# A change to a kernel

A Trainium2 kernel in raw Bass. Each change is traced through the code before it is run; then its result is given, and at the end why.

## The inputs

From the reference program:

~~~python
kernel_name = 'mk_gnn_preln_d2_gnn_r8_310ea3'
~~~

The reference program's inputs, by name, type and shape:

~~~text
x: float32 [6250, 64]
src: int32 [206250]
dst: int32 [206250]
L0_gnn_W1: float32 [64, 128]
L0_gnn_b1: float32 [128]
L0_gnn_W2: float32 [128, 128]
L0_gnn_b2: float32 [128]
L0_gnn_W3: float32 [128, 128]
L0_gnn_b3: float32 [128]
L0_gnn_W4: float32 [128, 64]
L0_gnn_b4: float32 [64]
L1_gnn_WM1: float32 [64, 128]
L1_gnn_bM1: float32 [128]
L1_gnn_WM2: float32 [128, 128]
L1_gnn_bM2: float32 [128]
L1_gnn_WM3: float32 [128, 64]
L1_gnn_bM3: float32 [64]
L1_gnn_WU1: float32 [128, 128]
L1_gnn_bU1: float32 [128]
L1_gnn_WU2: float32 [128, 128]
L1_gnn_bU2: float32 [128]
L1_gnn_WU3: float32 [128, 64]
L1_gnn_bU3: float32 [64]
~~~

## The kernel

This version passes the check below. Parts that the changes do not touch are left out, as marked.

~~~python
import numpy as np
import concourse.bass as bass
from concourse import mybir
from contextlib import ExitStack
FP32 = mybir.dt.float32
BF16 = mybir.dt.bfloat16
I32 = mybir.dt.int32
ALU = mybir.AluOpType
ACT = mybir.ActivationFunctionType
AX = mybir.AxisListType
P = 128
N = 6250
E = 206250
F = 64
H = 128
NW = -(-N // P)
NWP = -(-NW // 4) * 4
NB4 = NWP // 4
NT = -(-E // (P * P))
NCH = -(-E // P)
J = -(-(E // NW) // P) + 3
COLS = NT * P + 40
XM = J - 1
MAIN_X = 1
MAIN = NW + MAIN_X
# ... lines 26 to 32 left out
GMAX = NW * -(-NCH // J) + 3
# ... lines 34 to 42 left out
    def sb(self, name, shape, dt=FP32):
        return self.ctx.enter_context(self.nc.sbuf_tensor(f"{self.tag}_{name}", shape, dt))
    def ps(self, name, shape, dt=FP32):
        return self.ctx.enter_context(self.nc.psum_tensor(f"{self.tag}_{name}", shape, dt))
    def sem(self, name):
        self.sems.append(self.ctx.enter_context(self.nc.semaphore(f"{self.tag}_{name}")))
        return self.sems[-1]
# ... lines 50 to 55 left out
                def _(pool):
                    for s in self.sems:
                        pool.sem_clear(s)
# ... lines 59 to 61 left out
def sort_edges(nc, tag, src, dst, dram, row, left, load_rest):
    with ExitStack() as ctx:
        def sb(name, shape, dt):
            return ctx.enter_context(nc.sbuf_tensor(name, shape, dt))
        key = sb("key", [P, COLS], FP32)
        tile_of = sb("tile_of", [P, COLS], BF16)
        low = sb("low", [P, 2, COLS], BF16)
# ... lines 69 to 84 left out
        with Phase(nc, "columns") as ph:
# ... lines 86 to 105 left out
            pt = [ph.ps(f"pt{i}", [P, 4, P]) for i in range(4)]
            pe_ends = ph.ps("pe_ends", [NW, 2, P])
            pe_tot = ph.ps("pe_tot", [P, 1])
            loaded = ph.sem("edges_loaded")
            padded = ph.sem("padding_set")
# ... lines 111 to 117 stand in the diff
            table_out = ph.sem("table_written")
            table_in = ph.sem("table_read")
            table_done = ph.sem("table_ready")
            full = E // P
            in_last = full - (NT - 1) * P
            rest = E - full * P
            with nc.Block() as block:
# ... lines 125 to 147 left out
                def _(pool):
                    nc.gpsimd.memset(drow[:, NT - 1, :], FAR).then_inc(padded, 1)
                    nc.gpsimd.memset(srow[:, NT - 1, :], 0).then_inc(padded, 1)
                    kw = dict(allow_small_or_imprecise_dtypes=True)
                    nc.gpsimd.iota(free[:, :], [[1, P]], 0, 0, **kw).then_inc(consts, 1)
                    nc.gpsimd.iota(part[:, :], [[0, 1]], 0, 1, **kw).then_inc(consts, 1)
                    nc.gpsimd.iota(window_no[:, :], [[1, NW]], 0, 0, **kw).then_inc(consts, 1)
                    nc.gpsimd.iota(minus64w[:, :], [[-64, NW]], 0, 0, **kw).then_inc(consts, 1)
                    nc.gpsimd.iota(cid1[:, :], [[P, NT]], 1, 1, **kw).then_inc(consts, 1)
                    nc.gpsimd.iota(wgrid[:, :, :], [[1, NW], [0, NT]], 0, 0, **kw).then_inc(consts, 1)
                    nc.gpsimd.iota(steps[:, :], [[J, NCH // J + 1]], 0, 0, **kw).then_inc(consts, 1)
# ... lines 159 to 162 left out
                    nc.gpsimd.memset(low[:, :, NT * P:COLS], 0.0).then_inc(consts, 1)
# ... lines 164 to 168 left out
                    nc.gpsimd.iota(grid_r[:, :], [[1, SLOTS - MAIN]], MAIN_X + 1, 0, **kw).then_inc(grids, 1)
                @block.vector
                def _(dve):
# ... lines 172 to 196 left out
                    wide = [P, NW, NT]
                    v.tensor_tensor(hit[:, 0, :, :], dmax[:, None, :].broadcast_to(wide), wgrid[:, :, :], ALU.is_ge)
                    link(v.tensor_tensor(hit[:, 1, :, :], dmin[:, None, :].broadcast_to(wide), wgrid[:, :, :], ALU.is_le))
                    link(v.tensor_scalar(dmax[:, :], cid1[:, :], float(-1 - NT * P), None, ALU.add))
                    v.tensor_tensor(hit[:, 0, :, :], hit[:, 0, :, :], dmax[:, None, :].broadcast_to(wide), ALU.mult)
                    link(v.tensor_tensor(hit[:, 1, :, :], hit[:, 1, :, :], cid1[:, None, :].broadcast_to(wide), ALU.mult))
# ... lines 203 to 215 stand in the diff
                    link(v.tensor_scalar(span[:, 0:1], span[:, 0:1], float(NT * P), None, ALU.add))
                    link(v.tensor_tensor(span[:, 2:3], span[:, 1:2], span[:, 0:1], ALU.subtract))
                    link(v.tensor_scalar(stepped[:, :], steps[:, :], span[:, 2:3], None, ALU.is_lt))
# ... lines 219 to 225 left out
                    link(v.tensor_scalar(pairs_i[:, 1:2], pairs_i[:, 0:1], 1, None, ALU.logical_shift_right))
                    link(v.tensor_copy(pairs_f[:, 0:1], pairs_i[:, 1:2]))
# ... lines 228 to 239 stand in the diff
                    pe.wait_ge(step, ENDS_DONE)
                    for k in range(2):
                        nc.tensor.transpose(pe_ends[:, k, :], ends[:, k, :], ident[:, :]).then_inc(ends_turned, 1)
                    pe.wait_ge(counted, 1)
                    nc.tensor.matmul(pe_tot[:, :], onesf[:, :], span[:, 3:4], start=True, stop=True).then_inc(summed, 1)
        ph = sort_phase
        sb = ph.sb
        def pair(name, shape, dt):
            return [ph.sb(f"{name}{i}", shape, dt) for i in range(2)]
# ... lines 249 to 284 left out
        sem = ph.sem
# ... lines 286 to 326 left out
        with nc.Block() as block:
            @block.scalar
            def _(act):
# ... lines 330 to 332 left out
                def stage_key_of(col, w):
                    m = value("number", 1, GMAX)
                    act.wait_ge(bucketed, m)
                    nc.scalar.activation(stage_key[:, bass.ds((m + 1) & 1, 1), :].rearrange("p o j -> p (o j)"),
                                         key[:, bass.ds(col, J)], ACT.Identity,
                                         bias=minus64w[:, bass.ds(w, 1)]).then_inc(key_staged, 1)
                def stage_rest(m, col, w):
# ... lines 340 to 346 left out
                    nc.scalar.activation(stage_low[:, bass.ds(b, 1), :, :].rearrange("p o k j -> p (o k) j"), low[:, :, bass.ds(col, J)],
                                         ACT.Identity).then_inc(staged, 1)
                    act.wait_ge(bucketed, m + 2)
                    act.wait_ge(cargoed, m)
                    nc.scalar.activation(bucket_kept[:, bass.ds(b, 1), :, :].rearrange("p o a j -> p (o a j)"),
                                         bucket[:, bass.ds(b, 1), :, :].rearrange("p o a j -> p (o a j)"),
                                         ACT.Identity).then_inc(bucket_copied, 1)
# ... lines 354 to 376 left out
            def _(pool):
                pool.sem_inc(stage_free_pool, 2)
                pool.sem_inc(cargoed, 2)
# ... lines 380 to 390 left out
                def cargo_of(g, b, before, behind):
                    pool.wait_ge(rare_ready, g + 1)
                    pool.sem_inc(passed, 1)
                    rare = pool.value_load(meta[b][0:1, 1:2], min_val=0, max_val=RARE_BLOCKS)
                    pool.sem_inc(rare_seen, 1)
                    pool.wait_ge(extra_ready, g + 1)
                    pool.wait_ge(permuted, g + 1)
                    pool.sem_inc(passed, 1)
# ... lines 399 to 401 left out
                    with pool.If(rare > 0):
# ... lines 403 to 405 left out
                        pool.sem_inc(passed, 1)
# ... lines 407 to 412 left out
                    for k in range(2):
                        last = nc.gpsimd.tensor_tensor(cargo[b][:, k, NW:MAIN, :], extra[b][:, :, :],
                                                       stage_low[:, b, k, None, :].broadcast_to([P, MAIN_X, J]), ALU.mult)
                    last.then_inc(stage_free_pool, 1)
# ... lines 417 to 420 left out
                    for k in range(2):
                        last = nc.gpsimd.tensor_tensor(cargo[b][:, k, 0:NW, :], bucket_kept[:, b, :, :],
                                                       low_main[b][:, k, None, :].broadcast_to([P, NW, J]), ALU.mult)
                    last.then_inc(cargoed, 1)
# ... lines 425 to 427 left out
            def _(dve):
                v = nc.vector
                dve.sem_inc(stage_free_dve, 2)
                dve.sem_inc(bucketed, 2)
                dve.sem_inc(sorted_out, 2)
# ... lines 433 to 441 left out
                def to_bucket(g, b):
# ... lines 443 to 446 left out
                    v.tensor_tensor(bucket[:, b, :, :], grid_a[:, :, :],
                                    stage_key[:, b, None, :].broadcast_to([P, NW, J]), ALU.is_equal).then_inc(bucketed, 1)
                def place_rows(g, b):
                    dve.wait_ge(permuted, g + 1)
                    v.tensor_tensor(place[b][:, :, :], grid_k[:, :, :],
                                    row_of[b][:, None, :].broadcast_to([P, P, J]), ALU.is_equal).then_inc(placed, 1)
# ... lines 453 to 505 left out
                def rows_and_slots(g, b, waited):
# ... lines 507 to 530 left out
                    v.tensor_tensor(low_main[b][:, :, :], stage_low[:, b, :, :],
                                    is_main[:, None, :].broadcast_to([P, 2, J]), ALU.mult).then_inc(main_ready, 1)
# ... lines 533 to 539 left out
                    v.tensor_tensor(extra[b][:, :, :], grid_x[:, :, :],
                                    xslot[b][:, None, :].broadcast_to([P, MAIN_X, J]), ALU.is_equal).then_inc(extra_ready, 1)
                    dve.sem_inc(passed, 1)
# ... lines 543 to 566 left out
                v.tensor_scalar(left_f[:, 1:2], row[0:1, 2 * NW + 2:2 * NW + 3], float(KEPT), None, ALU.is_gt).then_inc(lanes, 1)
# ... lines 568 to 570 left out
            def _(pe):
                def base(g, b):
                    pe.wait_ge(bucketed, g + 3)
                    if not (isinstance(g, int) and g < 2):
                        pe.wait_ge(resets_set, g - 1)
                    for j in range(J):
                        nc.tensor.matmul(ps_base[b][:, :], tri[:, :], bucket[:, b, :, j],
                                         start=(j == 0), stop=(j == J - 1))
                    for j in range(J):
                        last = nc.tensor.matmul(ps_cnt[b][:, :], ones[:, :], bucket[:, b, :, j],
                                                start=(j == 0), stop=(j == J - 1))
                    last.then_inc(based, 1)
                def permute(g, b):
# ... lines 584 to 587 left out
                    for j in range(J):
                        last = nc.tensor.matmul(ps_sorted[b][:, :, :], place[b][:, :, j], cargo[b][:, :, :, j],
                                                start=(j == 0), stop=(j == J - 1))
                    last.then_inc(permuted, 1)
                def group(g, b, before, behind):
                    pe.wait_ge(picked_ready, g + 1)
                    pe.wait_ge(picked_by_pool, g + 1)
                    for i in range(NW // 7):
# ... lines 596 to 605 stand in the diff
                n = over_groups(pe, group)
                permute(n * 2 - 1, 1)
            @block.sync
            def _(sp):
                def store_columns(g, b):
                    sp.wait_ge(sorted_out, g + 3)
                    sp.dma_start(dram["main"][bass.ds(g, 1), :, :].rearrange("o p (k s) -> (o p) k s", k=2),
                                 sorted_sb[b][:, :, 0:MAIN]).then_inc(stored[b], 16)
                    sp.dma_start(dram["rare"][bass.ds(g, 1), :, :].rearrange("o p (k s) -> (o p) k s", k=2),
                                 sorted_sb[b][:, :, MAIN:SLOTS]).then_inc(rare_stored[b], 16)
                def store(g, b, before, behind):
# ... lines 617 to 621 left out
                for b in range(2):
                    sp.sem_inc(stored[b], 16)
                    sp.sem_inc(rare_stored[b], 16)
# ... lines 625 to 631 left out
                sp.sem_inc(passed, 1)
def known_pairs(eng, row):
    return eng.value_load(row[0:1, 2 * NW + 1:2 * NW + 2], min_val=NW // 2 - 2, max_val=KEPT // 2 - 2) + 2
def over_pairs(eng, row, body):
    n = known_pairs(eng, row)
    for b in range(2):
        body(b, b)
    with eng.Fori(1, n) as i:
        for b in range(2):
            body(i * 2 + b, b)
    return n
def aggregate(nc, tag, dram, row, parts, width, acc, build):
# ... lines 644 to 652 stand in the diff
        xtiles = [ph.sb(f"xtiles{i}", [P, MAIN_X, 3 * width], BF16) for i in range(2)]
        total = [ph.sb(f"total{i}", [P, width]) for i in range(2)]
        ps_out = [ph.ps(f"ps_out{i}", [P, 3, width]) for i in range(2)]
        meta_in = [ph.sem(f"meta_in{i}") for i in range(2)]
        meta_seen = ph.sem("meta_seen")
# ... lines 658 to 660 left out
        added = ph.sem("added")
        if build:
            grid4 = ph.sb("grid4", [P, P, 4], BF16)
# ... lines 664 to 669 stand in the diff
            cnt_ready = ph.sem("cnt_ready")
            cnt_copied = ph.sem("cnt_copied")
            kept = [ph.sem(f"kept{i}") for i in range(2)]
# ... lines 673 to 675 left out
        def at_start(g, upto):
            return isinstance(g, int) and g < upto
        def slot(k):
            return k % RING if k < B - 1 else RING
        def earlier(g, k):
            if k == B - 1:
                return g * B
# ... lines 683 to 688 stand in the diff
            return parts[:, c, :, :] if c < NW else xtiles[b][:, c - NW, :]
        with nc.Block() as block:
# ... lines 691 to 703 stand in the diff
                        if not at_start(g, 2):
                            if p < PIECES - 1:
                                sp.wait_ge(piece_used, (g - 2) * (PIECES - 1) + p + 1)
                            else:
                                sp.wait_ge(group_out, g - 1)
                        sp.dma_start(cnts[b][:, cs, :].rearrange("p c d -> p (c d)"),
                                     dram["counts"][bass.ds(g, 1), :, cs.start * P:cs.stop * P].rearrange("o p k -> (o p) k")
                                     ).then_inc(piece_in[b][p], 16)
                def both(g, b):
                    load_counts(g, b)
                    load(g, b)
                over_pairs(sp, row, load if build else both)
# ... lines 716 to 723 stand in the diff
                    a = [pool.value_load(metas[b][0:1, NW + x, 0:1], min_val=0, max_val=NW - 1) for x in range(MAIN_X)]
                    if not at_start(g, 2):
                        pool.wait_ge(group_out, g - 1)
                    for x in range(MAIN_X):
                        last = nc.gpsimd.tensor_copy(
# ... lines 729 to 735 stand in the diff
                wreg = dve.alloc_register(f"{tag}_window")
                def load_window(g, b):
# ... lines 738 to 771 stand in the diff
            @block.tensor
            def _(pe):
                def use(g, b, k):
                    if build:
                        pe.wait_ge(cnt_copied, g * B + k + 1)
                    elif k % PIECE == 0:
                        pe.wait_ge(piece_in[b][k // PIECE], (g - b) * 8 + 16)
                    if k == 0 and not at_start(g, 2):
                        pe.wait_ge(added, g - 1)
                    if k == B - 1:
                        pe.wait_ge(tiles_ready, g + 1)
                    for c in columns(k):
                        last = nc.tensor.matmul(ps_out[b][:, :, :], cnts[b][:, c, :], tile(b, c),
                                                start=(c == 0), stop=(c == MAIN - 1))
                    if k == B - 1:
                        last.then_inc(group_out, 1)
                    elif not build and k % PIECE == PIECE - 1:
# ... lines 789 to 800 stand in the diff
                        elif not at_start(g, 1):
                            use(g - 1, 1 - b, B - LAG + k)
                def use_all(g, b):
                    for k in range(B):
                        use(g, b, k)
                if build:
                    n = over_pairs(pe, row, count_and_use)
                    for k in range(B - LAG, B):
# ... lines 809 to 811 left out
            if build:
                @block.scalar
                def _(act):
                    def copy_counts(g, b):
                        if not at_start(g, 2):
                            act.wait_ge(group_out, g - 1)
                            act.wait_ge(kept[b], (g - b) * 8)
                        for k in range(B):
                            act.wait_ge(cnt_ready, g * B + k + 1)
                            c = columns(k)
                            nc.scalar.activation(cnts[b][:, c.start:c.stop, :], ps_cnts[slot(k)][:, 0:len(c), :],
                                                 ACT.Identity).then_inc(cnt_copied, 1)
                        act.wait_ge(cnt_copied, g * B + B)
                        act.dma_start(dram["counts"][bass.ds(g, 1), :, :].rearrange("o p k -> (o p) k"),
                                      cnts[b][:, :, :].rearrange("p c d -> p (c d)")).then_inc(kept[b], 16)
                    n = over_pairs(act, row, copy_counts)
                    for b in range(2):
                        act.wait_ge(kept[b], n * 16)
                    act.sem_inc(meta_seen, 1)
def aggregate_rest(nc, tag, dram, row, left, parts, width, acc):
    with Phase(nc, tag) as ph:
        meta = ph.sb("meta", [1, P, 4], I32)
        grid4 = ph.sb("grid4", [P, P, 4], BF16)
        cols = ph.sb("cols", [P, 2, SLOTS], BF16)
        hot = ph.sb("hot", [P, 2, P, 4], BF16)
        cnts = ph.sb("cnts", [P, 4, P], BF16)
        total = ph.sb("total", [P, width])
        ps_cnts = ph.ps("ps_cnts", [P, 4, P])
        ps_out = ph.ps("ps_out", [P, 3, width])
        grid_ready = ph.sem("grid_ready")
# ... lines 842 to 844 left out
        hot_ready = ph.sem("hot_ready")
        cnt_ready = ph.sem("cnt_ready")
# ... lines 847 to 850 left out
        seen = {e: ph.sem(f"{e}_seen") for e in ("sp", "dve", "act", "pe")}
        def over_rest(eng, name, of_group, of_block):
# ... lines 853 to 857 left out
            any_left = eng.value_load(left[0:1, 0:1], min_val=0, max_val=1)
            def groups(lo, hi, first_column, main_blocks):
                with eng.Fori(lo, hi) as g:
                    if name == "sp":
                        for s in seen.values():
                            eng.wait_ge(s, g + 1)
                        eng.dma_start(meta[:, :, :].rearrange("o p k -> o (p k)"),
                                      dram["meta"][bass.ds(g, 1), :, :].rearrange("o p k -> o (p k)")).then_inc(meta_in, 16)
                    eng.wait_ge(meta_in, g * 16 + 16)
                    eng.sem_inc(passed, 1)
# ... lines 868 to 874 left out
                    eng.sem_inc(seen[name], 1)
            with eng.If(any_left > 0):
                n = known_pairs(eng, row)
                groups(0, n * 2, MAIN, 0)
                more = eng.value_load(row[0:1, 2 * NW + 2:2 * NW + 3], min_val=0, max_val=GMAX)
                with eng.If(more > KEPT):
                    groups(KEPT, more, 0, MAIN_BLOCKS)
# ... lines 882 to 889 stand in the diff
            @block.sync
            def _(sp):
                def load_columns(g, number, m):
                    sp.wait_ge(added, m)
                    sp.dma_start(cols[:, :, 0:MAIN],
                                 dram["main"][bass.ds(g, 1), :, :].rearrange("o p (k s) -> (o p) k s", k=2)).then_inc(cols_in, 16)
                    sp.dma_start(cols[:, :, MAIN:SLOTS],
                                 dram["rare"][bass.ds(g, 1), :, :].rearrange("o p (k s) -> (o p) k s", k=2)).then_inc(cols_in, 16)
                over_rest(sp, "sp", load_columns, lambda column, m: None)
            @block.vector
            def _(dve):
# ... lines 901 to 909 stand in the diff
                    w = dve.snap(wreg, min_val=0, max_val=NW - 1)
                    v.tensor_tensor(hot[:, :, :, :], grid4[:, None, :, :].broadcast_to([P, 2, P, 4]),
                                    cols[:, :, None, bass.ds(column, 4)].broadcast_to([P, 2, P, 4]),
                                    ALU.is_equal).then_inc(hot_ready, 1)
                    dve.wait_ge(block_out, m)
                    v.tensor_reduce(total[:, :], ps_out[:, :, :].rearrange("p t f -> p f t"), AX.X,
                                    ALU.add).then_inc(totalled, 1)
                    dve.wait_ge(totalled, m)
                    to = acc[:, bass.ds(w, 1), :].rearrange("p o f -> p (o f)")
                    v.tensor_tensor(to, to, total[:, :], ALU.add).then_inc(added, 1)
                    dve.wait_ge(added, m + 1)
                    dve.sem_inc(passed, 1)
                over_rest(dve, "dve", start, add_block)
            @block.scalar
            def _(act):
                def copy_counts(column, m):
                    act.wait_ge(cnt_ready, m)
                    nc.scalar.activation(cnts[:, :, :], ps_cnts[:, :, :], ACT.Identity).then_inc(cnt_copied, 1)
                over_rest(act, "act", lambda g, number, m: None, copy_counts)
            @block.tensor
            def _(pe):
                def use(column, m):
                    pe.wait_ge(hot_ready, m)
                    for c in range(4):
                        last = nc.tensor.matmul(ps_cnts[:, c, :], hot[:, 0, :, c], hot[:, 1, :, c], start=True, stop=True)
                    last.then_inc(cnt_ready, 1)
                    tiles = []
                    for c in range(4):
                        a = pe.value_load(meta[0:1, bass.ds(column + c, 1), 0:1].rearrange("o s k -> o (s k)"),
                                          min_val=0, max_val=NW - 1)
                        tiles.append(parts[:, bass.ds(a, 1), :, :].rearrange("p o t f -> p (o t) f"))
                    pe.wait_ge(cnt_copied, m)
                    for c in range(4):
# ... lines 943 to 954 stand in the diff
        self.first, self.rest, self.second, self.third = (
            ph.sem(n) for n in ("part0_ready", "rest_ready", "part1_ready", "part2_ready"))
    def part0(self, act, q, w):
        self.nc.scalar.activation(self.parts[:, w, 0, :], self.x[:, w, :], ACT.Identity).then_inc(self.first, 1)
# ... lines 959 to 962 left out
    def part1(self, act, q, w):
        act.wait_ge(self.rest, q + 1)
        self.nc.scalar.activation(self.parts[:, w, 1, :], self.scratch[:, w, :], ACT.Identity).then_inc(self.second, 1)
# ... lines 966 to 1010 left out
            def _(pool):
                def square(q, w):
                    pool.wait_ge(centred, q + 1)
                    nc.gpsimd.tensor_tensor(scratch[:, w, :], out[:, w, :], out[:, w, :], ALU.mult).then_inc(squared, 1)
                in_turn([square])
                if split:
                    in_turn([lambda q, w: split.part2(pool, q, w)])
            @block.scalar
            def _(act):
                def root(q, w):
                    act.wait_ge(squares_summed, q + 1)
                    nc.scalar.activation(stats[:, 3, w], stats[:, 2, w], ACT.Sqrt, bias=eps[:, 0:1], scale=1.0 / F).then_inc(rooted, 1)
                def part0(q, w):
                    act.wait_ge(normalized, q + 1)
                    split.part0(act, q, w)
                act.wait_ge(eps_set, 1)
                in_turn([root] + ([part0, lambda q, w: split.part1(act, q, w)] if split else []))
# ... lines 1028 to 1032 left out
            def _(act):
                in_turn([lambda q, w: split.part0(act, q, w), lambda q, w: split.part1(act, q, w)])
            @block.vector
            def _(dve):
                in_turn([lambda q, w: split.subtract0(dve, q, w)])
            @block.gpsimd
            def _(pool):
                in_turn([lambda q, w: split.part2(pool, q, w)])
def perceptron(nc, tag, ident, x, hidden, last, width, finish):
    with Phase(nc, tag) as ph:
# ... lines 1043 to 1052 left out
        turned = ph.sem(f"turned")
        copied = ph.sem(f"turned_copied")
# ... lines 1055 to 1059 left out
        def over_batches(eng, stages, ahead=()):
# ... lines 1061 to 1073 left out
        with nc.Block() as block:
            @block.tensor
            def _(pe):
                def turn(n, b):
                    pe.wait_ge(fetched, n + 1)
                    pe.sem_inc(seen, 1)
                    for c in range(4):
                        last_ = nc.tensor.transpose(ps_t[b][:, c, :], xs[b][:, c, :], ident[:, :])
                    last_.then_inc(turned, 1)
                def layer(m):
                    def run(n, b):
                        if m:
                            pe.wait_ge(relued[m - 1], n + 1)
                        else:
                            pe.wait_ge(copied, n + 3)
# ... lines 1089 to 1100 left out
            def _(pool):
                pool.sem_inc(copied, 2)
                def fetch(n, b):
                    pool.wait_ge(copied, n + 1)
                    nc.gpsimd.tensor_copy(xs[b][:, :, :], x[:, bass.ds(n * 4, 4), :]).then_inc(fetched, 1)
                over_batches(pool, [fetch])
            @block.scalar
            def _(act):
                def relu(m):
                    def run(n, b):
                        act.wait_ge(product[m], n + 1)
                        nc.scalar.activation(hid[b][m][:, :], ps_h[b][:, :], ACT.Relu, bias=hidden[m][1]).then_inc(relued[m], 1)
                    return run
                over_batches(act, [relu(m) for m in range(len(hidden))])
            @block.vector
            def _(dve):
                dve.sem_inc(finished, 2)
                def copy(n, b):
                    dve.wait_ge(turned, n + 1)
                    nc.vector.tensor_copy(xt[b][:, :].rearrange("p (c e) -> p c e", c=4), ps_t[b][:, :, :]).then_inc(copied, 1)
                def end(n, b):
                    dve.wait_ge(last_product, n + 1)
                    finish(dve, n, ps_f[b], finishing).then_inc(finished, 1)
                over_batches(dve, [copy, end], (copy,))
# ... lines 1125 to 1128 left out
def gnn(nc, a, out):
    with ExitStack() as ctx:
        def sb(name, shape, dt=FP32):
            return ctx.enter_context(nc.sbuf_tensor(name, shape, dt))
        dram = {
            "main": nc.dram_tensor("main_columns", [GMAX, P, 2 * MAIN], BF16).ap(),
            "rare": nc.dram_tensor("rare_columns", [GMAX, P, 2 * (SLOTS - MAIN)], BF16).ap(),
            "meta": nc.dram_tensor("group_tables", [GMAX, P, 4], I32).ap(),
            "window": nc.dram_tensor("window_table", [2 * NW], I32).ap(),
            "counts": nc.dram_tensor("edge_counts", [KEPT, P, MAIN * P], BF16).ap(),
        }
        row = sb("row", [1, 2 * NW + 3], I32)
        left = sb("left", [1, 1], I32)
# ... lines 1142 to 1158 left out
        with nc.sbuf_tensor("ramp", [P, P], FP32) as ramp, nc.sbuf_tensor("lane", [P, 1], FP32) as lane, nc.Block() as block:
            @block.gpsimd
            def _(pool):
                nc.gpsimd.memset(xres[:, whole:NWP, :], 0.0).then_inc(zeroed, 1)
                kw = dict(allow_small_or_imprecise_dtypes=True)
                nc.gpsimd.iota(ramp[:, :], [[1, P]], 0, 0, **kw).then_inc(idx, 1)
                nc.gpsimd.iota(lane[:, :], [[0, 1]], 0, 1, **kw).then_inc(idx, 1)
            @block.vector
            def _(dve):
                dve.wait_ge(idx, 2)
                nc.vector.tensor_scalar(ident[:, :], ramp[:, :], lane[:, 0:1], None, ALU.is_equal).then_inc(idx, 1)
                dve.wait_ge(idx, 3)
# ... lines 1171 to 1203 left out
            def _(sp):
                sp.wait_ge(loaded, 16 * loads)
# ... lines 1206 to 1229 left out
            def _(sp):
                sp.dma_start(out[0:whole * P, :].rearrange("(w p) f -> p w f", p=P), xres[:, 0:whole, :]).then_inc(stored, 16)
                sp.dma_start(out[whole * P:N, :], xres[0:N - whole * P, whole, :]).then_inc(stored, 16)
                sp.wait_ge(stored, 32)
# ... lines 1234 to 1244 left out
        def _(dve):
            nc.vector.memset(x, 0.0)
# ... lines 1247 to 1259 left out
~~~

## The check

Each version is built for the chip and then run in the instruction-level simulator with its race detector on. The run must end, and the outputs must be finite and agree with the reference within bounds. A version can fail by a data race, a semaphore race, a deadlock, NaN or inf, wrong values, a read of memory that it has not written, or a refusal by the build. The simulator fills memory that was never written with NaN and refuses most reads of bytes that still belong to an earlier tile.

## Change 1, to the kernel above

~~~diff
--- before.py
+++ after.py
@@ -111,7 +111,7 @@
             consts = ph.sem("constants_ready")
             step = ph.sem("vector_steps")
             turned = ph.sem("columns_turned")
-            copied = ph.sem("columns_copied")
+            copied = [ph.sem(f"columns_copied{i}") for i in range(2)]
             ends_turned = ph.sem("ends_turned")
             counted = ph.sem("groups_counted")
             summed = ph.sem("groups_summed")
@@ -203,13 +203,13 @@
                     v.tensor_reduce(ends[:, 0, :], hit[:, 0, :, :], AX.X, ALU.min)
                     link(v.tensor_reduce(ends[:, 1, :], hit[:, 1, :, :], AX.X, ALU.max))
                     assert done[0] == ENDS_DONE
-                    for t in range(NT):
+                    for t in range(0, NT, 2):
                         dve.wait_ge(turned, t + 1)
                         c = slice(t * P, (t + 1) * P)
                         b = pt[t % 4]
                         v.tensor_copy(key[:, c], b[:, 0, :])
                         v.tensor_copy(tile_of[:, c], b[:, 1, :])
-                        v.tensor_copy(low[:, :, c], b[:, 2:4, :]).then_inc(copied, 1)
+                        v.tensor_copy(low[:, :, c], b[:, 2:4, :]).then_inc(copied[0], 1)
                     dve.wait_ge(ends_turned, 2)
                     v.tensor_reduce(span[:, 0:1], pe_ends[:, 0, :], AX.X, ALU.min)
                     link(v.tensor_reduce(span[:, 1:2], pe_ends[:, 1, :], AX.X, ALU.max))
@@ -228,12 +228,21 @@
                     v.tensor_copy(row[:, 2 * NW:2 * NW + 1], pairs_f[:, 0:1])
                     v.tensor_scalar(row[:, 2 * NW + 1:2 * NW + 2], pairs_f[:, 0:1], float(KEPT // 2 - 2), None, ALU.min)
                     v.tensor_scalar(row[:, 2 * NW + 2:2 * NW + 3], pairs_f[:, 0:1], 2.0, 4.0, ALU.mult, ALU.add).then_inc(table_done, 1)
+                @block.scalar
+                def _(act):
+                    for t in range(1, NT, 2):
+                        act.wait_ge(turned, t + 1)
+                        c = slice(t * P, (t + 1) * P)
+                        b = pt[t % 4]
+                        nc.scalar.activation(key[:, c], b[:, 0, :], ACT.Identity)
+                        nc.scalar.activation(tile_of[:, c], b[:, 1, :], ACT.Identity)
+                        nc.scalar.activation(low[:, :, c], b[:, 2:4, :], ACT.Identity).then_inc(copied[1], 1)
                 @block.tensor
                 def _(pe):
                     pe.wait_ge(step, ROWS_DONE)
                     for t in range(NT):
                         if t >= 4:
-                            pe.wait_ge(copied, t - 3)
+                            pe.wait_ge(copied[t % 2], (t - 4) // 2 + 1)
                         for k in range(4):
                             last = nc.tensor.transpose(pt[t % 4][:, k, :], rows[k][:, t, :], ident[:, :])
                         last.then_inc(turned, 1)
@@ -596,10 +605,10 @@
                         end = nc.tensor.matmul(ps_rank[:, :, :], ident[:, :], picked[:, 7 * i:7 * i + 7, :],
                                                start=(i == 0), stop=(i == NW // 7 - 1))
                     end.then_inc(summed, 1)
+                    if behind == 2:
+                        base(g + 2, b)
                     if before:
                         permute(g - 1, 1 - b)
-                    if behind == 2:
-                        base(g + 2, b)
                 pe.sem_inc(permuted, 2)
                 for b in range(2):
                     base(b, b)
@@ -644,9 +653,10 @@
     with Phase(nc, tag) as ph:
         B = MAIN_BLOCKS
         RING = 4
-        LAG = 2
+        LAG = 3
         PIECE = 4
         PIECES = -(-B // PIECE)
+        BY_POOL = B // 2
         assert (B - 1) % RING == 0
         metas = [ph.sb(f"metas{i}", [1, P, 4], I32) for i in range(2)]
         cnts = [ph.sb(f"cnts{i}", [P, MAIN, P], BF16) for i in range(2)]
@@ -664,6 +674,11 @@
             lists = [ph.sb(f"lists{i}", [P, 2, MAIN], BF16) for i in range(2)]
             hot = [ph.sb(f"hot{i}", [P, 2, P, 4], BF16) for i in range(RING + 1)]
             ps_cnts = [ph.ps(f"ps_cnts{i}", [P, 4, P]) for i in range(RING + 1)]
+            ramp = ph.sb("ramp", [P, P], BF16)
+            pool_hot = ph.sb("pool_hot", [P, 2, 4, P], BF16)
+            pool_list = ph.sb("pool_list", [P, 2, 4])
+            pool_list_ready = ph.sem("pool_list_ready")
+            pool_hot_ready = ph.sem("pool_hot_ready")
             grid_ready = ph.sem("grid_ready")
             list_in = [ph.sem(f"list_in{i}") for i in range(2)]
             hot_ready = ph.sem("hot_ready")
@@ -683,6 +698,8 @@
             return g * B + k - RING + (1 if k >= RING else 0)
         def unused(g, k):
             return at_start(g, 1) and (k < RING or k == B - 1)
+        def by_vector(g, k):
+            return g * (B - 1) + k + (0 if k > BY_POOL else 1)
         def columns(k):
             return range(4 * k, min(4 * k + 4, MAIN))
         def tile(b, c):
@@ -691,13 +708,16 @@
             @block.sync
             def _(sp):
                 def load(g, b):
+                    if build:
+                        if not at_start(g, 2):
+                            sp.wait_ge(hot_ready, (g - 1) * (B - 1))
+                            sp.wait_ge(pool_list_ready, g - 1)
+                        sp.dma_start(lists[b][:, :, :].rearrange("p k s -> p (k s)"),
+                                     dram["main"][bass.ds(g, 1), :, :].rearrange("o p k -> (o p) k")).then_inc(list_in[b], 16)
                     if not at_start(g, 2):
                         sp.wait_ge(added, g - 1)
                     sp.dma_start(metas[b][:, :, :].rearrange("o p k -> o (p k)"),
                                  dram["meta"][bass.ds(g, 1), :, :].rearrange("o p k -> o (p k)")).then_inc(meta_in[b], 16)
-                    if build:
-                        sp.dma_start(lists[b][:, :, :].rearrange("p k s -> p (k s)"),
-                                     dram["main"][bass.ds(g, 1), :, :].rearrange("o p k -> (o p) k")).then_inc(list_in[b], 16)
                 def load_counts(g, b):
                     for p in range(PIECES):
                         cs = slice(p * PIECE * 4, min(MAIN, (p + 1) * PIECE * 4))
@@ -716,8 +736,23 @@
             @block.gpsimd
             def _(pool):
                 if build:
-                    nc.gpsimd.iota(grid4[:, :, :], [[1, P], [0, 4]], 1, 0,
-                                   allow_small_or_imprecise_dtypes=True).then_inc(grid_ready, 1)
+                    kw = dict(allow_small_or_imprecise_dtypes=True)
+                    nc.gpsimd.iota(grid4[:, :, :], [[1, P], [0, 4]], 1, 0, **kw).then_inc(grid_ready, 1)
+                    nc.gpsimd.iota(ramp[:, :], [[1, P]], 1, 0, **kw).then_inc(grid_ready, 1)
+                    pool.wait_ge(grid_ready, 2)
+                def one_hots(g, b):
+                    pool.wait_ge(list_in[b], (g - b) * 8 + 16)
+                    if not at_start(g, 1):
+                        pool.wait_ge(cnt_ready, (g - 1) * B + BY_POOL + 1)
+                    pool.sem_inc(meta_seen, 1)
+                    nc.gpsimd.tensor_copy(pool_list[:, :, :], lists[b][:, :, 4 * BY_POOL:4 * BY_POOL + 4]).then_inc(pool_list_ready, 1)
+                    pool.wait_ge(pool_list_ready, g + 1)
+                    pool.sem_inc(meta_seen, 1)
+                    for side in range(2):
+                        for c in range(4):
+                            last = nc.gpsimd.tensor_scalar(pool_hot[:, side, c, :], ramp[:, :],
+                                                           pool_list[:, side, c:c + 1], None, ALU.is_equal)
+                    last.then_inc(pool_hot_ready, 1)
                 def fetch_tiles(g, b):
                     pool.wait_ge(meta_in[b], (g - b) * 8 + 16)
                     pool.sem_inc(meta_seen, 1)
@@ -729,7 +764,10 @@
                             xtiles[b][:, x, :].bitcast(I32),
                             parts[:, bass.ds(a[x], 1), :, :].rearrange("p o t f -> p (o t f)").bitcast(I32))
                     last.then_inc(tiles_ready, 1)
-                over_pairs(pool, row, fetch_tiles)
+                def hots_and_tiles(g, b):
+                    one_hots(g, b)
+                    fetch_tiles(g, b)
+                over_pairs(pool, row, hots_and_tiles if build else fetch_tiles)
             @block.vector
             def _(dve):
                 v = nc.vector
@@ -738,34 +776,40 @@
                     dve.wait_ge(meta_in[b], (g - b) * 8 + 16)
                     dve.sem_inc(meta_seen, 1)
                     dve.reg_mov(wreg, dve.value_load(metas[b][0:1, 0, 2:3], min_val=0, max_val=NW - 1))
-                def add_group(g, b):
-                    w = dve.snap(wreg, min_val=0, max_val=NW - 1)
+                def total_group(g, b):
                     dve.wait_ge(group_out, g + 1)
                     v.tensor_reduce(total[b][:, :], ps_out[b][:, :, :].rearrange("p t f -> p f t"), AX.X,
                                     ALU.add).then_inc(totalled, 1)
+                def add_group(g, b):
+                    w = dve.snap(wreg, min_val=0, max_val=NW - 1)
                     dve.wait_ge(totalled, g + 1)
                     to = acc[:, bass.ds(w, 1), :].rearrange("p o f -> p (o f)")
                     v.tensor_tensor(to, to, total[b][:, :], ALU.add).then_inc(added, 1)
                 def one_hots(g, b):
                     dve.wait_ge(list_in[b], (g - b) * 8 + 16)
                     for k in range(B):
-                        if not unused(g, k):
-                            dve.wait_ge(cnt_ready, earlier(g, k))
-                        c = columns(k)
-                        shape = [P, 2, P, len(c)]
-                        v.tensor_tensor(hot[slot(k)][:, :, :, 0:len(c)], grid4[:, None, :, 0:len(c)].broadcast_to(shape),
-                                        lists[b][:, :, None, c.start:c.stop].broadcast_to(shape),
-                                        ALU.is_equal).then_inc(hot_ready, 1)
+                        if k != BY_POOL:
+                            if not unused(g, k):
+                                dve.wait_ge(cnt_ready, earlier(g, k))
+                            c = columns(k)
+                            shape = [P, 2, P, len(c)]
+                            v.tensor_tensor(hot[slot(k)][:, :, :, 0:len(c)], grid4[:, None, :, 0:len(c)].broadcast_to(shape),
+                                            lists[b][:, :, None, c.start:c.stop].broadcast_to(shape),
+                                            ALU.is_equal).then_inc(hot_ready, 1)
                         if k == LAG + 3 and not at_start(g, 1):
+                            total_group(g - 1, 1 - b)
+                        if k == LAG + 4 and not at_start(g, 1):
                             add_group(g - 1, 1 - b)
                         if k == LAG + 5:
                             load_window(g, b)
                 def add_only(g, b):
                     load_window(g, b)
+                    total_group(g, b)
                     add_group(g, b)
                 if build:
                     dve.wait_ge(grid_ready, 1)
                     n = over_pairs(dve, row, one_hots)
+                    total_group(n * 2 - 1, 1)
                     add_group(n * 2 - 1, 1)
                 else:
                     over_pairs(dve, row, add_only)
@@ -789,12 +833,17 @@
                         last.then_inc(piece_used, 1)
                 def count_and_use(g, b):
                     for k in range(B):
-                        pe.wait_ge(hot_ready, g * B + k + 1)
+                        if k == BY_POOL:
+                            pe.wait_ge(pool_hot_ready, g + 1)
+                            hots = [pool_hot[:, side, :, :].rearrange("p c d -> p d c") for side in range(2)]
+                        else:
+                            pe.wait_ge(hot_ready, by_vector(g, k))
+                            hots = [hot[slot(k)][:, side, :, :] for side in range(2)]
                         if not unused(g, k):
                             pe.wait_ge(cnt_copied, earlier(g, k))
                         for c in range(len(columns(k))):
-                            last = nc.tensor.matmul(ps_cnts[slot(k)][:, c, :], hot[slot(k)][:, 0, :, c],
-                                                    hot[slot(k)][:, 1, :, c], start=True, stop=True)
+                            last = nc.tensor.matmul(ps_cnts[slot(k)][:, c, :], hots[0][:, :, c], hots[1][:, :, c],
+                                                    start=True, stop=True)
                         last.then_inc(cnt_ready, 1)
                         if k >= LAG:
                             use(g, b, k - LAG)
@@ -882,8 +931,10 @@
         with nc.Block() as block:
             @block.gpsimd
             def _(pool):
-                nc.gpsimd.iota(grid4[:, :, :], [[1, P], [0, 4]], 1, 0,
-                               allow_small_or_imprecise_dtypes=True).then_inc(grid_ready, 1)
+                any_left = pool.value_load(left[0:1, 0:1], min_val=0, max_val=1)
+                with pool.If(any_left > 0):
+                    nc.gpsimd.iota(grid4[:, :, :], [[1, P], [0, 4]], 1, 0,
+                                   allow_small_or_imprecise_dtypes=True).then_inc(grid_ready, 1)
                 for s in seen.values():
                     pool.sem_inc(s, 1)
                 pool.sem_inc(added, 1)
@@ -901,9 +952,9 @@
                 v = nc.vector
                 wreg = dve.alloc_register(f"{tag}_window")
                 dve.reg_mov(wreg, 0)
-                dve.wait_ge(grid_ready, 1)
                 def start(g, number, m):
                     dve.reg_mov(wreg, dve.value_load(meta[0:1, 0, 2:3], min_val=0, max_val=NW - 1))
+                    dve.wait_ge(grid_ready, 1)
                     dve.wait_ge(cols_in, number * 32)
                     dve.sem_inc(passed, 1)
                 def add_block(column, m):
@@ -943,12 +994,12 @@
                         last = nc.tensor.matmul(ps_out[:, :, :], cnts[:, c, :], tiles[c], start=(c == 0), stop=(c == 3))
                     last.then_inc(block_out, 1)
                 over_rest(pe, "pe", lambda g, number, m: None, use)
-QUARTERS = [slice(NWP * i // 4, NWP * (i + 1) // 4) for i in range(4)]
+SHARES = [slice(NWP * i // 4, NWP * (i + 1) // 4) for i in range(4)]
 def in_turn(stages):
-    for t in range(len(QUARTERS) + len(stages) - 1):
+    for t in range(len(SHARES) + len(stages) - 1):
         for s in reversed(range(len(stages))):
-            if 0 <= t - s < len(QUARTERS):
-                stages[s](t - s, QUARTERS[t - s])
+            if 0 <= t - s < len(SHARES):
+                stages[s](t - s, SHARES[t - s])
 class Splitter:
     def __init__(self, nc, ph, x, parts, scratch):
         self.nc, self.x, self.parts, self.scratch = nc, x, parts, scratch
~~~

### Trace

**Step 1. Hunks.**
- Columns phase: `copied` becomes two semaphores. DVE copies even `t`, a new ACT stream copies odd `t`, and PE waits on `copied[t % 2]`. Touched: banks `pt[0..3]`; `key`, `tile_of`, `low`.
- Sort, PE `group`: `base(g + 2, b)` moves ahead of `permute(g - 1, 1 - b)`.
- `aggregate`: `LAG` 2→3, `BY_POOL = B // 2`, new `ramp`, `pool_hot`, `pool_list` and two semaphores.
- SP `load`: lists go first, under new waits; metas stay under `added`.
- Pool: `one_hots` for block `BY_POOL`, ahead of `fetch_tiles`.
- DVE: skips that block; `add_group` is split in two.
- PE: takes `pool_hot` or `hot`, with counts from `by_vector`.
- `aggregate_rest`: the iota sits under `If`, and the `grid_ready` wait moves into `start`.
- `QUARTERS` is renamed `SHARES`.

**Step 2. Column copies.** E = 206250 gives NT = 13. DVE does t = 0,2,…,12 (7 increments), ACT t = 1,3,…,11 (6). PE at t=4 waits `copied[0]` ≥ 1, which is t=0, the last user of pt[0]. At t=5 it waits `copied[1]` ≥ 1, which is t=1. At t=8, `copied[0]` ≥ 3 is t=4; at t=12, ≥ 5 is t=8. All match. Can ACT and DVE meet in one bank? A `pt` tile is 4·128·4 = 2 KiB, one bank; DVE has 0 and 2, ACT 1 and 3. The increment hangs on the third of three ACT copies, and the Trainium skill (PSUM page) states that ScalarE and VectorE queues are strict FIFO. ACT reads fp32 PSUM and writes SBUF fp32 or bf16, which is legal, and the column slices are disjoint. Whether lines 125 to 147 already hold a scalar stream is not visible.

**Step 3. Base before permute.** `base(g+2)` waits `bucketed` ≥ g+5, which is two primes plus to_bucket(0..g+2), and `resets_set` ≥ g+1. Does overwriting ps_base[b] rely on the permute that used to come first? Its explicit guard is `pe.wait_ge(resets_set, g - 1)`, evaluated with g+2, so it does not use the permute. Can to_bucket(g+2) need permute(g-1)? `place_rows(g)` waits `permuted` ≥ g+1; with two primes that is permute(g-2), issued in PE group(g-1). `cargo_of(g)` asks the same. `stage_rest(m)` waits cargoed m, group m-2. None of the printed waits closes a cycle. The DVE order around the sorted-tile copy is in lines left out.

**Step 4. Constants.** MAIN = 50, so blocks of 4 give B = 13 (blocks 0..11 of 4 columns, block 12 of 2). (13-1)%4 = 0. BY_POOL = 6, columns 24..27, a full block.

**Step 5. Counts for hot.** Does `by_vector` match 12 DVE increments a group? Group 0: k=0 → 1, k=5 → 6, k=7 → 7, k=12 → 12. Group 1, k=0 → 13. These are exactly the increments. DVE at k=10 (slot 2) waits cnt_ready ≥ 13g+7, block 6; its own last write to that slot was k=2, consumed earlier. At k=2 of group g the wait is 13g−2, block 10 of g−1. Slot reuse holds.

**Step 6. Pool hots.** Writers come first: ramp is written by an iota and `pool.wait_ge(grid_ready, 2)` follows. `pool_list` is written by `tensor_copy`, then `pool.wait_ge(pool_list_ready, g + 1)`; that covers the Q7-core warning, and the work stays in the same partitions anyway. Rewriting pool_hot for group g waits cnt_ready ≥ 13(g−1)+7, the increment of PE block 6 of g−1. That also proves the earlier tensor_scalars finished, so pool_list's reuse is covered. ramp is 1..128, exact in bf16, with the same base 1 as grid4. The scalar is fp32 [P,1]; all operands are SBUF, legal on GpSimd. PE's view "p d c" at [:, :, c] is the 128 contiguous elements of column c, so orientation matches `hot[..., c]`. DVE's `grid_ready` ≥ 1 is met by the grid4 iota, first on a queue the skill calls strict FIFO.

**Step 7. Lists reload.** Load(g) waits hot_ready ≥ 12(g−1), all DVE reads through group g−2, and pool_list_ready ≥ g−1, the pool's read of g−2. For g=2: 12 and 1. For g=3: 24 and 2. Both readers of lists[b] are covered, and both have passed their `list_in[b]` wait before the next 16 increments. Metas keep `added` ≥ g−1: DVE loads window g−2 before adding it, and the pool's reads precede tiles_ready, group_out and then added.

**Step 8. LAG = 3.** PE in group g uses blocks 10, 11, 12 of g−1 at k=0,1,2, then 0..9 at k=3..12; the tail uses `range(B - LAG, B)` = 10..12, so each is used once. group_out for g−1 comes at PE k=2. DVE waits for it at k=6, after issuing hots 0..5, so PE can reach k=2. PE's use of block 0 in g waits added ≥ g−1, made in DVE group g−1 at k=7. ACT's copy_counts(g) waits group_out ≥ g−1, signalled in PE group g−1 at k=2. PE k=4 waits cnt_copied ≥ 13g+1, ACT's first copy. No circle appears.

**Step 9. Pool's queue.** Could one_hots(g+1) hold back something it needs? It comes after fetch_tiles(g) and waits PE block 6 of g. That block needs pool_hot_ready ≥ g+1, issued before fetch_tiles(g). fetch_tiles(g) needs metas(g), hence added ≥ g−1 in DVE group g−1, k=7; DVE there needs group_out of g−2, and tiles of g−2 are two pool turns back. At g=1 the pool waits cnt_ready ≥ 7, needing only pool_hot(0). The order progresses.

**Step 10. Split add.** total at k=6, add at k=7, load_window at k=8. `wreg` still holds g−1's window at k=7, since window g is loaded only at k=8. `dve.wait_ge(totalled, g + 1)` stands before the read of total. The non-build path and the tail call both halves.

**Step 11. aggregate_rest.** With left = 0 there is no iota and `start` never runs, because the groups sit in `eng.If(any_left > 0)`. With left = 1 the pool's own load of the same word takes the branch, and `start` waits grid_ready ≥ 1 before the first `hot`. The primes on `seen` and `added` remain outside the If. The printed uses of QUARTERS are all renamed.

**Step 12. Space.** Growth is 256 + 2048 + 32 bytes per partition, small. PSUM in `aggregate` stays 5 + 2 banks.

**Step 13. Weighing.** No printed line yields a fault. The residual risks are hidden: the DVE order around to_bucket(g+2), which could give a deadlock, and any scalar stream in lines 125 to 147. The riskiest new access is the lists reload against the pool's and DVE's reads, closed by `sp.wait_ge(hot_ready, (g - 1) * (B - 1))` and `sp.wait_ge(pool_list_ready, g - 1)`. The forecast is a pass.

Verdict before the run: it passes the check (chance of passing: 80 in 100).

### Result

The version passed the check.

## Why change 1 passed

A near version failed with a data race:

~~~text
PsumBankConflict: PSUM bank conflict (core 0): DVE READ(columns_pt0) and the earlier Activation READ(columns_pt0) both use PSUM bank 0, partitions 0-31, and nothing orders them: the earlier instruction is Activation instruction #1 and engine DVE is only synchronized with Activation instructions through #0.
Prior Instruction I-242 : ACT Activation wait:S[columns_columns_turned]>=1 out=[dt.bfloat16@low_set:[[3408, 128], [1704, 2], [1, 128]]] in=[dt.float32@columns_pt0_set+256:[[512, 128], [1, 256]], 0, 1, 0] func=ActivationFunctionType.Identity  update:S[columns_low_copied]++1
[cut]
~~~

From that version to this one (the hunks that bear on the fault; 10 others are left out):

~~~diff
--- before.py
+++ after.py
@@ -112,6 +112,5 @@
             step = ph.sem("vector_steps")
             turned = ph.sem("columns_turned")
-            copied = ph.sem("columns_copied")
-            low_copied = ph.sem("low_copied")
+            copied = [ph.sem(f"columns_copied{i}") for i in range(2)]
             ends_turned = ph.sem("ends_turned")
             counted = ph.sem("groups_counted")
@@ -205,10 +204,11 @@
                     link(v.tensor_reduce(ends[:, 1, :], hit[:, 1, :, :], AX.X, ALU.max))
                     assert done[0] == ENDS_DONE
-                    for t in range(NT):
+                    for t in range(0, NT, 2):
                         dve.wait_ge(turned, t + 1)
                         c = slice(t * P, (t + 1) * P)
                         b = pt[t % 4]
                         v.tensor_copy(key[:, c], b[:, 0, :])
-                        v.tensor_copy(tile_of[:, c], b[:, 1, :]).then_inc(copied, 1)
+                        v.tensor_copy(tile_of[:, c], b[:, 1, :])
+                        v.tensor_copy(low[:, :, c], b[:, 2:4, :]).then_inc(copied[0], 1)
                     dve.wait_ge(ends_turned, 2)
                     v.tensor_reduce(span[:, 0:1], pe_ends[:, 0, :], AX.X, ALU.min)
@@ -231,7 +231,11 @@
                 @block.scalar
                 def _(act):
-                    for t in range(NT):
+                    for t in range(1, NT, 2):
                         act.wait_ge(turned, t + 1)
-                        nc.scalar.activation(low[:, :, t * P:(t + 1) * P], pt[t % 4][:, 2:4, :], ACT.Identity).then_inc(low_copied, 1)
+                        c = slice(t * P, (t + 1) * P)
+                        b = pt[t % 4]
+                        nc.scalar.activation(key[:, c], b[:, 0, :], ACT.Identity)
+                        nc.scalar.activation(tile_of[:, c], b[:, 1, :], ACT.Identity)
+                        nc.scalar.activation(low[:, :, c], b[:, 2:4, :], ACT.Identity).then_inc(copied[1], 1)
                 @block.tensor
                 def _(pe):
@@ -239,6 +243,5 @@
                     for t in range(NT):
                         if t >= 4:
-                            pe.wait_ge(copied, t - 3)
-                            pe.wait_ge(low_copied, t - 3)
+                            pe.wait_ge(copied[t % 2], (t - 4) // 2 + 1)
                         for k in range(4):
                             last = nc.tensor.transpose(pt[t % 4][:, k, :], rows[k][:, t, :], ident[:, :])
~~~

The place where the near version broke is the new scalar copy stream in the columns phase. DVE and ACT both read the transposed tiles there, and each `pt` tile of `[P, 4, P]` fp32 fills one 2 KiB bank.

`for t in range(0, NT, 2)` on DVE and `for t in range(1, NT, 2)` on ACT, with `b = pt[t % 4]`, give DVE only `pt[0]` and `pt[2]`, and ACT only `pt[1]` and `pt[3]`. The two readers never share a bank, so they need no order between them. PE rewrites a bank only after `pe.wait_ge(copied[t % 2], (t - 4) // 2 + 1)`, which names the copy of tile t-4, made by the same engine.

The near version split each tile by content instead. DVE took `b[:, 0, :]` and `b[:, 1, :]`, and ACT took `pt[t % 4][:, 2:4, :]`. Both waited only on `turned`, so nothing kept them from reading one bank at once. The message names that pair: an Activation READ at `columns_pt0_set+256` and a DVE READ of `columns_pt0`, bank 0, with nothing ordering them. Disjoint columns do not help. The rule comes from the message, and the PSUM skill page agrees: ScalarE and VectorE reads of one bank and quadrant collide, reads against reads included.

On a chip. No chip run of this version is shown, and a pass in the simulator leaves that open.

The trace in hindsight. The forecast was right. Step 2 decided it: it counted 7 and 6 copies, recounted PE's waits and gave DVE banks 0 and 2, ACT 1 and 3.

Step 3 has one false phrase: "stage_rest(m) waits cargoed m, group m-2". With two primes, `cargoed` ≥ m needs m-2 cargo increments, groups 0 to m-3, so the last is group m-3. The finding there survives. Step 9's "needing only pool_hot(0)" holds for the pool's part alone: `cnt_ready` ≥ 7 also needs DVE's hots 0..5 and ACT's first copies, none of which waits on a later pool turn.

The other counts recompute: `by_vector` 6, 7, 12, 13; reload waits 12 and 24; `13g+7` and `13g−2`; 256 + 2048 + 32 bytes.

Steps 2 and 3 left open a hidden scalar stream and the DVE order around `to_bucket`; the pass settles both for the simulator. Step 13 ranked the lists reload as riskiest, whereas the fault that the near run shows lay in the bank split.

To carry over. When PSUM evacuation is shared between VectorE and ScalarE, check that the two engines take different banks, or different quadrants, at any one time; splitting one bank by columns leaves even two reads in conflict. Then check that the writer's reuse wait counts the engine that emptied that bank.
